# A change to a kernel

A Trainium2 kernel in Tile. Each change is traced through the code before it is run; then its result is given, and at the end why.

## The inputs

From the reference program:

~~~python
kernel_name = 'mk_conv_attn_hybrid_d2_conv_nchw128_f0d9c6'
~~~

The reference program's inputs, by name, type and shape:

~~~text
x: float32 [4, 128, 64, 64]
L0_conv_Wq: float32 [64, 128]
L0_conv_sq: float32 [64]
L0_conv_bq: float32 [64]
L0_conv_Wk: float32 [64, 128]
L0_conv_sk: float32 [64]
L0_conv_bk: float32 [64]
L0_conv_Wvg: float32 [256, 128]
L0_conv_svg: float32 [256]
L0_conv_bvg: float32 [256]
L0_conv_Wp: float32 [128, 128]
L0_conv_sp: float32 [128]
L0_conv_bp: float32 [128]
L1_attn_W: float32 [128, 128]
L1_attn_b: float32 [128]
L1_ffn_W: float32 [128, 128]
L1_ffn_V: float32 [128, 128]
L1_ffn_gamma: float32 [128]
L1_ffn_beta: float32 [128]
~~~

## The kernel

This version passes the check below. Parts that the changes do not touch are left out, as marked.

~~~python
from collections import deque
from contextlib import ExitStack
from functools import partial
import concourse.bass as bass
import concourse.tile as tile
from concourse import mybir
from concourse.masks import make_identity
from concourse._compat import with_exitstack
F32 = mybir.dt.float32
I32 = mybir.dt.int32
AF = mybir.ActivationFunctionType
ALU = mybir.AluOpType
AX = mybir.AxisListType
PSUM = bass.MemoryType.PSUM
DRAM = bass.MemoryType.DRAM
P = 128
B, C, N = 4, 128, 4096
DQ = 64
SCALE = DQ ** -0.5
GROUP = 4
NT = N // P
EPS_GN, EPS_LN, EPS_BN = 1e-5, 1e-5, 1e-5
QB = 512
NB = N // QB
NQ = QB // P
PAIRS = NT // 2
LAG = 2
SHIFT = 48.0
L, W = 32, 10
G = N // L
GB = QB // L
DEN_LO, DEN_HI = 2.0**-60, 2.0**100
TOL = 2.0**-18
SQ, BQ, SK, BK, SG, BG, GAMMA, BETA = range(8)
# ... lines 35 to 43 left out
):
# ... lines 45 to 47 left out
    const = ctx.enter_context(tc.tile_pool(name="const", bufs=1))
    dram = ctx.enter_context(tc.tile_pool(name="dram", bufs=1, space=DRAM))
    wxs_d = dram.tile([B, P, L // 2, G, 2], F32, name="wxs_d")
    t_d = dram.tile([B, NB, P, 4, NQ, 32], F32, name="t_d")
    turn_d = [dram.tile([P, QB], F32, name=f"turn{i}_d") for i in range(8)]
    t2_d = dram.tile([B, C, N], F32, name="t2_d")
    wx_d = dram.tile([B, C, N], F32, name="wx_d")
    w = const.tile([P, 8 * P], F32, name="w")
    w_q, w_k, w_v, w_g, w_p, w_a, w_f, v_t = (w[:, bass.ts(i, P)] for i in range(8))
    par = const.tile([P, 8], F32, name="par")
    bpc = const.tile([P, 1], F32, name="bpc")
    bc = const.tile([P, 4, P], F32, name="bc")
    def load():
        nc.sync.dma_start(w, wts)
        nc.sync.dma_start(par, cols)
        for i in (0, 1):
            nc.sync.dma_start(bc[:, i, :], rows[i, :].partition_broadcast(P))
        nc.sync.dma_start(bpc, rows[3:4, :].rearrange("a p -> p a"))
        for i in (2, 3):
            nc.sync.dma_start(bc[:, i, :], rows[i, :].partition_broadcast(P))
    def col(i):
        return par[:, i : i + 1]
    ident = const.tile([P, P], F32, name="ident")
    make_identity(nc, ident)
    gavg = const.tile([P, P], F32, name="gavg")
# ... lines 73 to 82 left out
    quart = const.tile([P, P], F32, name="quart")
# ... lines 84 to 94 left out
    own = const.tile([P, 4], F32, name="own")
    nc.vector.tensor_reduce(own, ident.rearrange("p (a i) -> p a i", a=4), AX.X, ALU.add)
    mhalf = const.tile([P, NQ], F32, name="mhalf")
    nc.gpsimd.memset(mhalf, -0.5)
    ones = const.tile([P, 1], F32, name="ones")
    nc.gpsimd.memset(ones, 1.0)
    shift = const.tile([P, 1], F32, name="shift")
    nc.gpsimd.memset(shift, -SHIFT)
    w_vs, w_ps = w_v, w_p
    par2 = const.tile([P, 2], F32, name="par2")
    def scales():
        nc.vector.tensor_mul(w_v, w_v, bc[:, 0, :])
        nc.vector.tensor_mul(w_p, w_p, bc[:, 2, :])
        nc.vector.tensor_scalar(par2, par[:, SG : BG + 1], 0.5, None, ALU.mult)
    def shifts():
        nc.vector.tensor_scalar(bpc, bpc, -1.0, None, ALU.add)
    def inv_sqrt(dst, var, eps):
        n = dst.shape[1]
        nc.gpsimd.tensor_scalar(dst, var, eps, None, ALU.add)
        nc.gpsimd.tensor_tensor(dst, dst, mhalf[:, :n], ALU.pow)
    par_ok = const.tile([P, 4], F32, name="par_ok")
# ... lines 116 to 121 left out
    with ExitStack() as st:
        ps = st.enter_context(tc.tile_pool(name="ps_f", bufs=1, space=PSUM))
        bad = const.tile([1, 1], I32, name="bad")
        n_ok = ps.tile([1, 1], F32, tag="f", name="n_ok")
# ... lines 126 to 134 left out
class Work:
    def __init__(self):
        self.now = 0
        self.chains = []
    def __len__(self):
        return len(self.chains)
    def add(self, tasks, behind=1, alone=False, first=False):
        before = [c for c in self.chains if not c["alone"]]
        chain = dict(
            tasks=deque(tasks), ready=self.now + tasks[0][0], count=0, behind=behind, alone=alone,
            before=before[-1] if before and not alone and not first else None,
        )
        self.chains.insert(0 if first else len(self.chains), chain)
    def may(self, c):
        b = c["before"]
        if c["ready"] > self.now:
            return False
        if b is None or not b["tasks"]:
            return True
        return c["behind"] is not None and b["count"] > c["count"] + c["behind"]
    def step(self, c):
        task = c["tasks"].popleft()[1]
        c["count"] += 1
        if c["tasks"]:
            c["ready"] = self.now + c["tasks"][0][0]
        else:
            self.chains.remove(c)
        task()
    def run(self):
        for c in self.chains:
            if self.may(c):
                self.step(c)
                return True
        return False
    def force(self):
        self.step(self.chains[0])
# ... lines 171 to 173 left out
):
    nc = tc.nc
    keep_ctx = ExitStack()
    keep = keep_ctx.enter_context(tc.tile_pool(name="keep", bufs=1))
    bn_st = keep.tile([P, B * NB, 6], F32, name="bn_st")
    den_all = keep.tile([P, 2 * B * NT], F32, name="den_all")
    mv = keep.tile([P, 2], F32, name="bn_mv")
    gain = keep.tile([P, 1], F32, name="gain")
    bias = keep.tile([P, 1], F32, name="bias")
    first_y = keep.tile([P, 1], F32, name="first_y")
    half = keep.tile([P, 1], F32, name="half")
    nc.gpsimd.memset(half, 0.5)
    first_bias = keep.tile([P, 1], F32, name="first_bias")
    with ExitStack() as st:
        big = st.enter_context(tc.tile_pool(name="big", bufs=1))
        ep = st.enter_context(tc.tile_pool(name="ep", bufs=4))
        accp = st.enter_context(tc.tile_pool(name="accp", bufs=1))
        work = st.enter_context(tc.tile_pool(name="work", bufs=1))
        stat = st.enter_context(tc.tile_pool(name="stat", bufs=4))
        ps_o = keep_ctx.enter_context(tc.tile_pool(name="ps_o", bufs=3, space=PSUM))
        ps_m = keep_ctx.enter_context(tc.tile_pool(name="ps_m", bufs=1, space=PSUM))
        scores_ctx = ExitStack()
        ps_s = scores_ctx.enter_context(tc.tile_pool(name="ps_s", bufs=2, space=PSUM))
        ahead: deque = deque()
        pending = Work()
        def nothing():
            if ahead:
                ahead.popleft()()
        done = set()
        def flush(until=None):
            while pending and until not in done:
                pending.force()
        def attention(score_mm, bias, scale, weigh, finish, need):
            fifo: deque = deque()
            o = None
            def pop():
                nonlocal o
                n, p, e, acc = fifo.popleft()
                if p == 0:
                    o = None
                o = weigh(o, n, p, e)
                if p == PAIRS - 1:
                    finish(n, o, acc)
            for n in range(NB):
                acc = first = None
                for p in range(PAIRS):
                    need(n, p)
                    ps = ps_s.tile([P, 2, QB], F32, tag="s", name="ps")
# ... lines 222 to 224 left out
                    e = ep.tile([P, 2, QB], F32, tag="e", name="e")
# ... lines 226 to 228 left out
                    elif p == 1:
                        acc = accp.tile([P, 2, QB], F32, tag="acc", name="acc", bufs=2)
                        nc.vector.tensor_tensor(acc, first, e, ALU.add)
                    else:
                        nc.vector.tensor_tensor(acc, acc, e, ALU.add)
                    fifo.append((n, p, e, acc))
                    if len(fifo) > LAG:
                        pop()
                        if p == 0:
                            pop()
                    if ahead:
                        ahead.popleft()()
                    else:
                        pending.run()
                    pending.now += 1
            while fifo:
                pop()
        def halves(lhsT, rhs):
            cols = rhs.shape[-1]
            m = ps_s.tile([P, 2, QB], F32, tag="s", name="m2")
            for r in range(2):
                rs = bass.ts(r, DQ)
                nc.tensor.matmul(m[:, r, :cols], lhsT=lhsT[rs], rhs=rhs[rs], start=True, stop=True)
            return m[:, 0, :cols], m[:, 1, :cols]
        def turn_out(blocks, dst):
            d = work.tile([P, 4, NQ, 32], F32, tag="d", name="d", bufs=2)
            turned = nc.vector.transpose(d.rearrange("q a j i -> q j a i"), blocks)
            if n_moves == 1:
                tc.keep_in_program_order(turned)
            for f in range(4):
                nc.sync.dma_start(
                    dst.rearrange("(a i) m -> i a m", a=4)[:, :, bass.ts(f, P)],
                    d[bass.ts(f, 32)].rearrange("i a j k -> i a (j k)"),
                )
        def move(blocks, dst):
            nonlocal n_moves
            via = turn_d[n_moves % len(turn_d)]
            n_moves += 1
            turn_out(blocks, via)
            nc.sync.dma_start(dst, via)
        n_moves = 0
        def layernorm(src, dst):
            mv = stat.tile([P, NQ, 2], F32, tag="mv", name="mv")
            rstd = stat.tile([P, NQ], F32, tag="rstd", name="rstd")
            sums: deque = deque()
            for j in range(NQ):
                s6 = stat.tile([P, 6], F32, tag="s6", name="s6")
                nc.vector.bn_stats(s6, src[j])
                sums.append((mv[:, j, :], s6))
                if j > 0:
                    nc.vector.bn_aggr(*sums.popleft())
            nc.vector.bn_aggr(*sums.popleft())
            inv_sqrt(rstd, mv[:, :, 1], EPS_LN)
            for j in range(NQ):
                nc.vector.tensor_scalar(
                    dst[j], src[j], mv[:, j, 0:1], rstd[:, j : j + 1],
                    ALU.subtract, ALU.mult,
                )
        def tiles(t):
            return [t[:, :, j, :] for j in range(NQ)]
        def flat(t):
            return t.rearrange("q p j i -> q (p j i)")
        def quarters(t):
            return [t[:, j, :].rearrange("q (p i) -> q p i", p=4) for j in range(NQ)]
        def both(first, second):
            def run():
                first()
                second()
            return run
        def prepare(b, bank):
            nxt = keep.tile([P, 4 * N], F32, tag="next", name="nxt")
# ... lines 300 to 302 left out
            mv = stat.tile([P, 2], F32, tag="gmv", name="gmv", bufs=2)
            dev = stat.tile([P, 3], F32, tag="gdev", name="gdev", bufs=2)
            s6 = stat.tile([P, 8, 6], F32, tag="gs6", name="gs6", bufs=1)
# ... lines 306 to 308 left out
            def stats(i):
                for j in range(2 * i, 2 * i + 2):
                    nc.vector.bn_stats(s6[:, j, :], xg[:, bass.ts(j, 512)])
            def mean():
                nc.vector.bn_aggr(mv, s6.rearrange("p a b -> p (a b)"))
                m = ps_m.tile([P, 1], F32, tag="m", name="gm")
                nc.tensor.matmul(m, lhsT=gavg, rhs=mv[:, 0:1], start=True, stop=True)
                nc.vector.tensor_copy(dev[:, 0:1], m)
                nc.vector.tensor_sub(dev[:, 1:2], mv[:, 0:1], dev[:, 0:1])
                nc.vector.scalar_tensor_tensor(
                    dev[:, 1:2], dev[:, 1:2], dev[:, 1:2], mv[:, 1:2], ALU.mult, ALU.add
                )
            def variance():
                m = ps_m.tile([P, 1], F32, tag="m", name="gv")
                nc.tensor.matmul(m, lhsT=gavg, rhs=dev[:, 1:2], start=True, stop=True)
                nc.vector.tensor_copy(dev[:, 2:3], m)
                inv_sqrt(dev[:, 2:3], dev[:, 2:3], EPS_GN)
            def normalise(i):
                xs = xg[:, bass.ts(i, N // 8)]
                normed = nc.vector.tensor_scalar(
                    xs, xs, dev[:, 0:1], dev[:, 2:3], ALU.subtract, ALU.mult
                )
                if b == 0 and i % 4 > 0:
                    tc.keep_in_program_order(normed)
            def product(ch, m):
                nc.tensor.matmul(m, lhsT=wt["qk"], rhs=xg[:, bass.ts(ch, 512)], start=True, stop=True)
            lo, hi = slice(0, DQ), slice(DQ, P)
            def queries_of(ch, m):
                cs = bass.ts(ch, 512)
                nc.vector.tensor_scalar(
                    q[lo, cs], m[lo, :], par[lo, SQ : SQ + 1], par[lo, BQ : BQ + 1],
                    ALU.mult, ALU.add,
                )
                nc.scalar.activation(
                    q[hi, cs], m[lo, :], AF.Identity, bias=par[lo, BQ : BQ + 1],
                    scale=par[lo, SQ : SQ + 1],
                )
            def keys_of(ch, m, at=slice(0, 512)):
                ks = k[lo if ch < 4 else hi, bass.ts(ch % 4, 512)]
                nc.vector.tensor_scalar(
                    ks[:, at], m[hi, at], par[hi, SK : SK + 1], par[hi, BK : BK + 1],
                    ALU.mult, ALU.add,
                )
            def queries_keys(ch):
                m = bank(False)
                product(ch, m)
                queries_of(ch, m)
                keys_of(ch, m)
# ... lines 357 to 375 left out
            def values(ch):
# ... lines 377 to 387 left out
                nc.scalar.activation(vc, vc, AF.Tanh, scale=0.5)
                nc.vector.tensor_scalar(vc, vc, 0.5, 0.5, ALU.mult, ALU.add)
            def gate(ch):
                cs = bass.ts(ch, 512)
                m = bank(ch % 2 == 0)
                nc.tensor.matmul(m, lhsT=wt["g"], rhs=xg[:, cs], start=True, stop=True)
                nc.scalar.activation(
                    xg[:, cs], m, AF.Tanh, bias=par2[:, 1:2], scale=par2[:, 0:1]
                )
                nc.vector.tensor_scalar(xg[:, cs], xg[:, cs], 0.5, 0.5, ALU.mult, ALU.add)
            norm = [partial(stats, i) for i in range(4)] + [mean, variance]
            chunks = []
# ... lines 400 to 411 left out
        def layer0(b, gate, q, k, v, need):
            h = big.tile([P, NT, C], F32, tag="h", name="h")
            qt = big.tile([P, N], F32, tag="qt", name="qt")
            def score_mm(n, p, half):
                r = bass.ts(half, DQ)
                return k[r, bass.ts(p, P)], q[r, bass.ts(n, QB)]
            def weigh(o, n, p, e):
                if o is None:
                    o = [ps_o.tile([P, QB], F32, tag="o", name=f"o{r}") for r in range(2)]
                for h in range(2):
                    for r in range(2):
                        rs = bass.ts(r, DQ)
                        nc.tensor.matmul(
                            o[r], lhsT=v[rs, p + h * PAIRS, :], rhs=e[rs, h, :],
                            start=(p == 0 and h == 0), stop=(p == PAIRS - 1 and h == 1),
                        )
                return o
            def finish(n, o, acc):
                cs, ts = bass.ts(n, QB), bass.ts(n, NQ)
                og = work.tile([P, QB], F32, tag="og", name="og")
                nc.scalar.copy(og, o[1])
                nc.vector.tensor_tensor(og, o[0], og, ALU.add)
                nc.vector.tensor_tensor(og, og, gate[:, cs], ALU.mult)
                rinv = stat.tile([P, NQ], F32, tag="rinv", name="rinv")
                xb = work.tile([P, QB], F32, tag="xb", name="xb")
                t = work.tile([P, 4, NQ, 32], F32, tag="t", name="t", bufs=2)
                yt = work.tile([P, 4, NQ, 32], F32, tag="h2", name="yt")
                nc.sync.dma_start(xb, x[b, :, cs])
                biased = nc.gpsimd.tensor_scalar(xb, xb, bpc, None, ALU.add)
                if b == 0 and n == 0:
                    tc.keep_in_program_order(biased)
                sub = stat.tile([P, 4, NQ], F32, tag="sub", name="sub", bufs=2)
                def sums():
                    half, blocks = acc[:, 0, :], acc[:, 1, :]
                    nc.vector.tensor_tensor(half, half, blocks, ALU.add)
                    nc.vector.transpose(blocks, half)
                    nc.vector.tensor_reduce(
                        sub, blocks.rearrange("q (f j k) -> q f j k", j=NQ, f=4), AX.X, ALU.add
                    )
                    move(xb.rearrange("c (f j k) -> c j f k", j=NQ, f=4), flat(t))
                def denominators():
                    m0, m1 = halves(quart, sub.rearrange("q f j -> q (f j)"))
                    tot = stat.tile([P, 4, NQ], F32, tag="tot", name="tot", bufs=2)
                    both = tot.rearrange("q f j -> q (f j)")
                    nc.vector.tensor_copy(both, m0)
                    nc.vector.tensor_tensor(both, both, m1, ALU.add)
                    nc.vector.tensor_tensor(
                        tot, tot,
                        own.rearrange("q (f j) -> q f j", j=1).to_broadcast([P, 4, NQ]), ALU.mult,
                    )
                    den = den_all[:, b * NT + n * NQ : b * NT + (n + 1) * NQ]
                    nc.vector.tensor_reduce(den, tot.rearrange("q f j -> q j f"), AX.X, ALU.add)
                    nc.vector.reciprocal(rinv, den)
                def projection():
                    m0, m1 = halves(wt["ps"], og)
                    nc.scalar.copy(og, m1)
                    nc.vector.tensor_tensor(og, m0, og, ALU.add)
                    move(og.rearrange("c (f j k) -> c j f k", j=NQ, f=4), flat(yt))
                def tokens():
                    for j in range(NQ):
                        nc.vector.scalar_tensor_tensor(
                            t[:, :, j, :], yt[:, :, j, :], rinv[:, j : j + 1], t[:, :, j, :],
                            ALU.mult, ALU.add,
                        )
                    nc.sync.dma_start(t_d[b, n], t)
                    layernorm(tiles(t), quarters(h[:, ts, :]))
                    move(h[:, ts, :].rearrange("q j (p i) -> q j p i", p=4), qt[:, cs])
                    hn = h[:, ts, :].rearrange("q j c -> q (j c)")
                    nc.gpsimd.tensor_scalar(hn, hn, 1.0, None, ALU.add)
                    done.add((b, n))
                pending.add([(0, sums), (4, denominators), (2, projection), (4, tokens)], behind=None)
            attention(score_mm, None, SCALE, weigh, finish, need)
            return h, qt
        def layer1(b, h, qt):
            oacc = big.tile([P, NB, QB], F32, tag="oacc", name="oacc")
            dd = big.tile([P, 2, NQ * QB], F32, tag="dd", name="dd")
            tt = big.tile([P, 3, NQ * QB], F32, tag="tt", name="tt")
# ... lines 489 to 496 left out
            def queries(n):
                cs = bass.ts(n, QB)
                m = ps_m.tile([P, QB], F32, tag="m", name="mq")
                moved = qt[:, cs].rearrange("c (p j k) -> c j p k", j=NQ, p=4)
                nc.tensor.matmul(m, lhsT=wt["a"], rhs=moved, start=True, stop=True)
                nc.scalar.copy(qt[:, cs], m)
# ... lines 503 to 520 left out
            def order(n):
                return [0, 1] if b == B - 1 and n == 0 else list(range(n, -1, -1))
            def turns(n, a):
                return a < n and not (b == B - 1 and n == 1)
            def upper(n, a):
                return a == n > 0
            STEPS = [[slice(0, 512), slice(512, 896)], [slice(0, 256), slice(256, 384)]]
            def columns(n, a, i, half, e):
                if upper(n, a):
                    j = 2 * i + half
                    return slice(j * P, QB), e.rearrange("p a b -> p (a b)")[:, STEPS[i][half]]
                return slice(0, QB), e[:, half, :]
            def packed(d, n, a):
                if upper(n, a):
                    return d[:, : 4 * 6 * 32].rearrange("q (f s j) -> q f s j", f=4, s=6)
                return d.rearrange("q (f b k j) -> q f b k j", f=4, b=NQ, k=NQ)
            def turn_tiles(n, a, i, e, d):
                if upper(n, a):
                    flat_e = e.rearrange("p a b -> p (a b)")
                    for at, s in (
                        ((slice(128, 256), slice(0, 1)), (slice(256, 512), slice(1, 4, 2)),
                         (slice(640, 896), slice(2, 5, 2)))
                        if i == 0 else ((slice(128, 256), slice(5, 6)),)
                    ):
                        nc.vector.transpose(
# ... lines 546 to 554 left out
            def send(n, a, d, t, queue, fs):
                size = (6 if upper(n, a) else 16) * 32
                for p in range(4):
                    for f in fs:
                        queue.dma_start(
                            t[bass.ts(f, 32), bass.ts(p, size)], d[bass.ts(p, 32), bass.ts(f, size)]
                        )
            def own_products():
                _, n, t, o = own_turned.popleft()
                assert any(f[0] == n for f in fifo)
                t = t[:, : 4 * 6 * 32].rearrange("q (p s k) -> q p s k", p=4, s=6)
                for j, s in ((3, 3), (2, 1), (1, 0)):
                    nc.tensor.matmul(
                        o[:, : j * P], lhsT=h[:, NQ * n + j, :],
                        rhs=t[:, :, s : s + j, :].rearrange("q p k j -> q k p j"),
                        start=False, stop=False,
                    )
            def direct():
                n, a, i, e, o = fifo.popleft()
                for half in range(2):
                    cols, es = columns(n, a, i, half, e)
                    nc.tensor.matmul(
                        o[:, cols], lhsT=h[:, NQ * a + 2 * i + half, :], rhs=es,
                        start=(a == order(n)[0] and i == 0 and half == 0),
                        stop=(a == order(n)[-1] and i == 1 and half == 1),
                    )
                if a == order(n)[-1] and i == 1:
                    part(n, o)
            def reversed_products():
                _, n, a, t = turned.popleft()
                ot = ps_o.tile([P, QB], F32, tag="o", name="ot")
                for j in range(NQ):
                    nc.tensor.matmul(
                        ot, lhsT=h[:, NQ * n + j, :],
                        rhs=t.rearrange("q (p b k j) -> q b k p j", p=4, b=NQ, k=NQ)[:, j],
                        start=(j == 0), stop=(j == NQ - 1),
                    )
                part(a, ot)
            def part(n, o):
                if n in begun:
                    nc.vector.tensor_tensor(oacc[:, n, :], oacc[:, n, :], o, ALU.add)
                else:
                    nc.vector.tensor_copy(oacc[:, n, :], o)
                begun.add(n)
                parts[n] += 1
                if parts[n] == NB - n - (b == B - 1 and n == 0):
                    finish(n)
            def finish_moved(n):
                cs = bass.ts(n, QB)
                rinv = stat.tile([P, NQ], F32, tag="rinv", name="rinv")
                t = ot = th = None
                def sums():
                    nonlocal t, ot
                    t = work.tile([P, 4, NQ, 32], F32, tag="t", name="t1", bufs=2)
                    nc.sync.dma_start(t, t_d[b, n])
                    ot = work.tile([P, 4, NQ, 32], F32, tag="og", name="otk")
                    move(oacc[:, n, :].rearrange("c (j f k) -> c j f k", j=NQ, f=4), flat(ot))
                def tokens():
                    nonlocal th
                    reciprocals(n, ot.rearrange("q p j i -> q j p i"), AX.XY, rinv)
                    for j in range(NQ):
                        nc.vector.scalar_tensor_tensor(
                            t[:, :, j, :], ot[:, :, j, :], rinv[:, j : j + 1], t[:, :, j, :],
                            ALU.mult, ALU.add,
                        )
                    h2 = work.tile([P, 4, NQ, 32], F32, tag="h2", name="h2m")
                    layernorm(tiles(t), tiles(h2))
                    th = work.tile([P, QB], F32, tag="th", name="thm")
                    move(h2.rearrange("q p j i -> q j p i"), th)
                    turn_out(t.rearrange("q p j i -> q j p i"), t2_d[b, :, cs])
                def inputs():
                    recurrence_inputs(n, th, ps_m.tile([P, QB], F32, tag="m", name="mw"))
                pending.add([(0, sums), (8, tokens), (8, inputs)])
            def reciprocals(n, o, axes, rinv):
                at = (B + b) * NT + n * NQ
                den = den_all[:, at : at + NQ]
                nc.vector.tensor_reduce(den, o, axes, ALU.add)
                nc.vector.tensor_scalar(den, den, 1.0 / C, None, ALU.mult)
                nc.vector.reciprocal(rinv, den)
            def recurrence_inputs(n, th, m):
                nc.tensor.matmul(m, lhsT=wt["f"], rhs=th, start=True, stop=True)
                nc.vector.bn_stats(bn_st[:, b * NB + n, :], m)
                m = m.rearrange("p (g i s) -> p i g s", i=L // 2, s=2)
                if b == B - 1 and n == 0:
                    last_inputs.append(m)
                elif b == B - 1:
                    nc.vector.tensor_copy(wxs[:, :, b, bass.ts(n, GB), :], m)
                else:
                    wx = work.tile([P, L // 2, GB, 2], F32, tag="wx", name="wx")
                    nc.vector.tensor_copy(wx, m)
                    nc.sync.dma_start(wxs_d[b, :, :, bass.ts(n, GB), :], wx)
            def finish(n):
                if b < B - 1 or n >= 4:
                    return finish_moved(n)
                cs = bass.ts(n, QB)
                rinv = stat.tile([P, NQ], F32, tag="rinv", name="rinv")
                t = work.tile([P, 4, NQ, 32], F32, tag="t", name="t1", bufs=2)
                if b == B - 1 and n == 0:
                    one, two = (ep.tile([P, 2, QB], F32, tag="e", name="last") for _ in range(2))
                    h2, t1 = (one[:, r, :].rearrange("q (j c) -> q j c", j=NQ) for r in range(2))
                    th = two[:, 0, :]
                    def bank():
                        return ps_o.tile([P, QB], F32, tag="o", name="ml")
                else:
                    h2 = work.tile([P, NQ, C], F32, tag="h2", name="h2")
                    th = work.tile([P, QB], F32, tag="th", name="th")
                    t1 = work.tile([P, NQ, C], F32, tag="og", name="t1b")
                    def bank():
                        return ps_m.tile([P, QB], F32, tag="m", name="m1")
                nc.sync.dma_start(t, t_d[b, n])
                def tokens():
                    m = bank().rearrange("q (j c) -> q j c", j=NQ)
                    for j in range(NQ):
                        nc.tensor.transpose(m[:, j, :], oacc[:, n, bass.ts(j, P)], ident)
                    if b == B - 1 and n == 0:
                        take_banks()
                    reciprocals(n, m, AX.X, rinv)
                    for j in range(NQ):
                        nc.vector.scalar_tensor_tensor(
                            t1[:, j, :].rearrange("q (p i) -> q p i", p=4),
                            m[:, j, :].rearrange("q (p i) -> q p i", p=4), rinv[:, j : j + 1],
                            t[:, :, j, :], ALU.mult, ALU.add,
                        )
                    layernorm(quarters(t1), quarters(h2))
                def result():
                    turn_out(t1.rearrange("q j (p i) -> q j p i", p=4), t2_d[b, :, cs])
                def turn():
                    m = bank()
                    for j in range(NQ):
                        nc.tensor.transpose(m[:, bass.ts(j, P)], h2[:, j, :], ident)
                    nc.scalar.copy(
                        th.rearrange("c (p j k) -> c j p k", j=NQ, p=4),
                        m.rearrange("c (j p k) -> c j p k", j=NQ, p=4),
                    )
                    result()
                def inputs():
                    recurrence_inputs(n, th, bank())
                if b == B - 1 and n == 0:
                    pending.add([(0, tokens)], first=True)
                    pending.add([(0, turn), (0, inputs)])
                elif b == B - 1 and n == 1:
                    pending.add([(0, tokens), (4, turn), (2, inputs)])
                elif b == B - 1 and n < 4:
                    pending.add([(0, tokens), (2, turn), (2, inputs)])
                else:
                    pending.add([(0, tokens), (8, turn), (2, inputs)])
            for n in [NB - 2, NB - 1] + list(range(NB - 3, -1, -1)):
                o = None
# ... lines 703 to 705 left out
                for a in order(n):
                    if turns(n, a) or upper(n, a):
                        d = dd[:, n_turned % 2]
                        t = tt[:, n_turned % 3]
                        n_turned += 1
                    for i in range(2):
                        ps = ps_s.tile([P, 2, QB], F32, tag="s", name="ps")
                        e = ep.tile([P, 2, QB], F32, tag="e", name="e")
                        if a == n == 0 and i == 1:
                            quarter(n, ps, e, before)
                        else:
                            width = 0
                            for half in range(2):
# ... lines 719 to 729 left out
                            )
                            if turns(n, a) or upper(n, a):
                                turn_tiles(n, a, i, e, packed(d, n, a))
                        if unsent:
                            unsent.popleft()()
                        before = e
                        if o is None:
                            o = ps_o.tile([P, QB], F32, tag="o", name="o")
                        if n == NB - 2 and i == 0 and a > 0:
                            queries(a - 1)
                        elif n == NB - 2 and a == 0 and i == 1:
                            flush((b, NB - 1))
                            queries(NB - 1)
                        fifo.append((n, a, i, e, o))
                        clock += 1
                        if own_turned and own_turned[0][0] <= clock:
                            own_products()
                        if len(fifo) > LAG:
                            direct()
                            if a == order(n)[0] and i == 0:
                                direct()
                        if turned and turned[0][0] <= clock:
                            reversed_products()
                        if not pending.run():
                            nothing()
                        pending.now += 2
                    if turns(n, a) or upper(n, a):
                        own = 3 if upper(n, a) else 2
                        send(n, a, d, t, nc.sync, range(own))
                        for f in range(own, NQ):
                            unsent.append(partial(send, n, a, d, t, nc.scalar, (f,)))
                    if upper(n, a):
                        own_turned.append((clock + 3, n, t, o))
                    elif turns(n, a):
                        turned.append((clock + 4, n, a, t))
            while unsent:
                unsent.popleft()()
# ... lines 767 to 770 left out
            for _ in turned:
                pending.add([(0, reversed_products)], alone=True)
        HB = B // 2
        banks = [[None] * 3 for _ in range(2)]
        last_inputs = []
        ordered = ExitStack()
        def mark(m, cols):
            nc.tensor.matmul(
                m[:, :cols], lhsT=ident, rhs=bc.rearrange("p a c -> p (a c)")[:, :cols],
                start=True, stop=True, skip_group_check=True,
            )
        def take_banks():
            scores_ctx.close()
            ps_r = keep_ctx.enter_context(tc.tile_pool(name="ps_r", bufs=1, space=PSUM))
            for i in (1, 2):
                for r in range(2):
                    banks[r][i] = ps_r.tile([P, QB], F32, tag=f"r{r}{i}", name="ps_r")
            banks[0][0] = ps_o.tile([P, QB], F32, tag="o", name="ps_r")
            banks[1][0] = ps_m.tile([P, QB], F32, tag="m", name="ps_r")
            for r in range(2):
                for i in range(3):
                    mark(banks[r][i], HB * G)
            busy(4)
        def busy(times):
            for _ in range(times):
                mark(banks[0][0], QB)
        def own_bank(_):
            return ps_m.tile([P, 512], F32, tag="m", name="mp")
        def first_bank(spare):
            return ps_o.tile([P, QB], F32, tag="o", name="po") if spare else own_bank(spare)
        parts0, norm, chunks, gates = prepare(0, first_bank)
        load()
        def warm(cols):
            m = ps_o.tile([P, QB], F32, tag="o", name="warm")
            nc.tensor.matmul(
                m[:, :cols], lhsT=ident, rhs=parts0[0][:, 1536 : 1536 + cols], start=True, stop=True
            )
# ... lines 808 to 823 left out
        def need(n, p):
            if n == 0:
                while p // 4 > 0 and n_ahead - len(ahead) < 4 * (p // 4):
                    ahead.popleft()()
        for b in range(B):
# ... lines 829 to 834 left out
            else:
                wxs = keep.tile([P, L // 2, B, G, 2], F32, tag="next", name="wxs")
# ... lines 837 to 850 left out
        nc.scalar.activation(first_y, shift, AF.Sigmoid)
        nc.vector.bn_aggr(mv, bn_st.rearrange("p a b -> p (a b)"))
        inv_sqrt(gain, mv[:, 1:2], EPS_BN)
        nc.vector.tensor_copy(wxs[:, :, B - 1, :GB, :], last_inputs[0])
        nc.vector.tensor_add(first_bias, of_half, col(BETA))
        nc.vector.tensor_mul(gain, gain, col(GAMMA))
        nc.vector.tensor_mul(bias, mv[:, 0:1], gain)
        nc.vector.tensor_sub(first_bias, first_bias, bias)
        nc.vector.tensor_sub(bias, col(BETA), bias)
    with ExitStack() as st:
        scan = st.enter_context(tc.tile_pool(name="scan", bufs=1))
        t2 = scan.tile([P, B, N], F32, name="t2s")
        for b in range(B):
            nc.sync.dma_start(t2[:, b, :], t2_d[b])
        y = scan.tile([P, L // 2, B, G, 2], F32, name="y")
        state = scan.tile([P, B, G + 1], F32, name="state")
# ... lines 867 to 869 left out
        def bank(k, s):
            return banks[s][k % 3][:, : HB * G].rearrange("p (b g) -> p b g", g=G)
        def at(tile_, i, bs):
            return tile_[:, i // 2, bs, :, i % 2]
        def preload(k):
            if k < len(steps):
                for s, bs in enumerate(halves):
                    nc.vector.tensor_scalar(bank(k, s), at(wxs, steps[k], bs), gain, None, ALU.mult)
# ... lines 878 to 908 left out
        ok = scan.tile([P, 2, 2 * B * NT], F32, name="ok")
# ... lines 910 to 913 left out
        gap = scan.tile([P, B, G - 1], F32, name="gap")
# ... lines 915 to 920 left out
def general(tc, x, out, t2_d, wx_d, weights, col, par, bc, ident, gavg, inv_sqrt):
    nc = tc.nc
    w_q, w_k, w_vs, w_g, w_ps, w_a, w_f, v_t = weights
    QB = 256
    NQ = QB // P
    NB = N // QB
    KC = 1024
    NC = N // KC
    CS = 256
    LS = 128
    ctx = ExitStack()
    keep = ctx.enter_context(tc.tile_pool(name="gkeep", bufs=1))
    bn_st = keep.tile([P, B * NB, 6], F32, name="gbn_st")
    with ExitStack() as st:
        big = st.enter_context(tc.tile_pool(name="g_big", bufs=1))
        pp = st.enter_context(tc.tile_pool(name="g_pp", bufs=14))
        ptp = st.enter_context(tc.tile_pool(name="g_ptp", bufs=3))
        work = st.enter_context(tc.tile_pool(name="g_work", bufs=2))
        stat = st.enter_context(tc.tile_pool(name="g_stat", bufs=8))
        ps_s = st.enter_context(tc.tile_pool(name="g_ps_s", bufs=2, space=PSUM))
        ps_t = st.enter_context(tc.tile_pool(name="g_ps_t", bufs=2, space=PSUM))
        ps_o = st.enter_context(tc.tile_pool(name="g_ps_o", bufs=1, space=PSUM))
        ps_m = st.enter_context(tc.tile_pool(name="g_ps_m", bufs=1, space=PSUM))
        pending: deque = deque()
        def pop():
            if pending:
                pending.popleft()()
        def flush():
            while pending:
                pop()
        def attention(score_mm, scale, v, key_tile, finish):
            def scores(n, s):
                mx = stat.tile([P, NC], F32, tag="mx", name="mx")
                ls = stat.tile([P, NC], F32, tag="ls", name="ls")
                chunks = []
                for c in range(NC):
                    ps = ps_s.tile([P, 2, 512], F32, tag="s", name="ps")
# ... lines 958 to 960 left out
                    p = pp.tile([P, KC], F32, tag="p", name="p")
# ... lines 962 to 967 left out
                nmax = stat.tile([P, 1], F32, tag="nmax", name="nmax")
# ... lines 969 to 973 left out
                rinv = stat.tile([P, 1], F32, tag="rinv", name="rinv")
# ... lines 975 to 977 left out
            def weigh(o, probs, s, alone):
                pairs = [(c, j) for c in (2 * s, 2 * s + 1) for j in range(0, KC // P, 2)]
                ready: deque = deque()
                def products():
                    c, j, pt = ready.popleft()
                    for i in range(2):
                        nc.tensor.matmul(
                            o, lhsT=v[:, key_tile(c, j + i), :], rhs=pt[:, i, :],
                            start=(c == 0 and j + i == 0),
                            stop=(c == NC - 1 and j + i == KC // P - 1),
                        )
                for m, (c, j) in enumerate(pairs):
                    tp = ps_t.tile([P, 2, QB], F32, tag="t", name="tp")
# ... lines 991 to 995 left out
                    pt = ptp.tile([P, 2, QB], F32, tag="pt", name="pt")
# ... lines 997 to 1008 left out
            for n in range(NB + 1):
                now = []
                for s in range(NQ):
                    if n < NB:
                        now.append(scores(n, s))
                    if before is not None:
                        if s == 0:
                            o = ps_o.tile([P, QB], F32, tag="o", name="o")
# ... lines 1017 to 1020 left out
        def layernorm(src, dst):
            mv = stat.tile([P, NQ, 2], F32, tag="mv", name="mv")
            rstd = stat.tile([P, NQ], F32, tag="rstd", name="rstd")
            for j in range(NQ):
                s6 = stat.tile([P, 6], F32, tag="s6", name="s6")
                nc.vector.bn_stats(s6, src[:, j, :])
                nc.vector.bn_aggr(mv[:, j, :], s6)
            inv_sqrt(rstd, mv[:, :, 1], EPS_LN)
            for j in range(NQ):
                nc.vector.tensor_scalar(
                    dst[:, j, :], src[:, j, :], mv[:, j, 0:1], rstd[:, j : j + 1],
                    ALU.subtract, ALU.mult,
                )
        def group_norm(b):
            xb = big.tile([P, N], F32, tag="x", name="xb")
            for i in range(2):
                nc.sync.dma_start(xb[:, bass.ts(i, N // 2)], x[b, :, bass.ts(i, N // 2)])
            xg = big.tile([P, N], F32, tag="xg", name="xg")
            mv = stat.tile([P, 2], F32, tag="gmv", name="gmv")
            dev = stat.tile([P, 3], F32, tag="gdev", name="gdev")
            def stats():
                s6 = stat.tile([P, 8, 6], F32, tag="gs6", name="gs6", bufs=1)
                for i in range(8):
                    nc.vector.bn_stats(s6[:, i, :], xb[:, bass.ts(i, 512)])
                nc.vector.bn_aggr(mv, s6.rearrange("p a b -> p (a b)"))
            def mean():
                m = ps_m.tile([P, 1], F32, tag="m", name="gm")
                nc.tensor.matmul(m, lhsT=gavg, rhs=mv[:, 0:1], start=True, stop=True)
                nc.vector.tensor_copy(dev[:, 0:1], m)
                nc.vector.tensor_sub(dev[:, 1:2], mv[:, 0:1], dev[:, 0:1])
                nc.vector.scalar_tensor_tensor(
                    dev[:, 1:2], dev[:, 1:2], dev[:, 1:2], mv[:, 1:2], ALU.mult, ALU.add
                )
            def normalise():
                m = ps_m.tile([P, 1], F32, tag="m", name="gv")
                nc.tensor.matmul(m, lhsT=gavg, rhs=dev[:, 1:2], start=True, stop=True)
                nc.vector.tensor_copy(dev[:, 2:3], m)
                inv_sqrt(dev[:, 2:3], dev[:, 2:3], EPS_GN)
                nc.vector.tensor_scalar(
                    xg, xb, dev[:, 0:1], dev[:, 2:3], ALU.subtract, ALU.mult
                )
            return xb, xg, [stats, mean, normalise]
        def project(xg):
            q = big.tile([P, N], F32, tag="q", name="q")
            k = big.tile([P, N // 2], F32, tag="k", name="k")
            v = big.tile([P, NT, P], F32, tag="v", name="v")
            for ch in range(N // 512):
                cs = bass.ts(ch, 512)
                ps = ps_s.tile([P, 2, 512], F32, tag="s", name="pqk")
# ... lines 1070 to 1079 left out
                pv = ps_s.tile([P, 2, 512], F32, tag="s", name="pvg")
# ... lines 1081 to 1097 left out
        def layer0(xb, gate, q, k, v):
            t = big.tile([P, NT, C], F32, tag="t", name="t")
            h = big.tile([P, NT, C], F32, tag="h", name="h")
            qt = big.tile([P, N], F32, tag="qt", name="qt")
            def score_mm(i, c, half):
                r = bass.ts(half, DQ)
                return q[r, bass.ts(i, P)], k[r, bass.ts(c, 512)]
            def key_tile(c, j):
                return (c + 4 * (j // 4)) * 4 + j % 4
            def finish(n, o, rinv):
                cs, ts = bass.ts(n, QB), bass.ts(n, NQ)
                og = work.tile([P, QB], F32, tag="og", name="og")
                nc.vector.tensor_tensor(og, o, gate[:, cs], ALU.mult)
                def tokens():
                    m = ps_m.tile([P, 2 * NQ, P], F32, tag="m", name="mt")
                    for j in range(NQ):
                        nc.tensor.transpose(m[:, j, :], xb[:, bass.ts(n * NQ + j, P)], ident)
                    for j in range(NQ):
                        nc.tensor.matmul(
                            m[:, NQ + j, :], lhsT=og[:, bass.ts(j, P)], rhs=w_ps,
                            start=True, stop=True,
                        )
                    nc.vector.tensor_tensor(
                        t[:, ts, :], m[:, :NQ, :], bc[:, 3:4, :].to_broadcast([P, NQ, P]), ALU.add
                    )
                    for j in range(NQ):
                        tj = t[:, n * NQ + j, :]
                        nc.vector.scalar_tensor_tensor(
                            tj, m[:, NQ + j, :], rinv[j], tj, ALU.mult, ALU.add
                        )
                    layernorm(t[:, ts, :], h[:, ts, :])
                ht = work.tile([P, QB], F32, tag="ht", name="ht")
                def turn():
                    m = ps_m.tile([P, QB], F32, tag="m", name="mh")
                    for j in range(NQ):
                        nc.tensor.transpose(m[:, bass.ts(j, P)], h[:, n * NQ + j, :], ident)
                    nc.scalar.copy(ht, m)
                def queries():
                    m = ps_m.tile([P, QB], F32, tag="m", name="mq")
                    nc.tensor.matmul(m, lhsT=w_a, rhs=ht, start=True, stop=True)
                    nc.vector.tensor_copy(qt[:, cs], m)
                pending.extend([tokens, turn, queries])
            attention(score_mm, SCALE, v, key_tile, finish)
            return t, h, qt
        def layer1(b, t, h, qt):
            def score_mm(i, c, half):
                return qt[:, bass.ts(i, P)], qt[:, bass.ts(2 * c + half, 512)]
            def key_tile(c, j):
                return c * (KC // P) + j
            def finish(n, o, rinv):
                cs, ts = bass.ts(n, QB), bass.ts(n, NQ)
                og = work.tile([P, QB], F32, tag="og", name="oa")
                nc.vector.tensor_copy(og, o)
                h2 = work.tile([P, NQ, C], F32, tag="h2", name="h2")
                th = work.tile([P, 2, QB], F32, tag="th", name="th")
                def tokens():
                    m = ps_m.tile([P, NQ, P], F32, tag="m", name="mt")
                    for j in range(NQ):
                        nc.tensor.transpose(m[:, j, :], og[:, bass.ts(j, P)], ident)
                    for j in range(NQ):
                        tj = t[:, n * NQ + j, :]
                        nc.vector.scalar_tensor_tensor(
                            tj, m[:, j, :], rinv[j], tj, ALU.mult, ALU.add
                        )
                    layernorm(t[:, ts, :], h2)
                def turn():
                    m = ps_m.tile([P, 2, QB], F32, tag="m", name="mh")
                    for j in range(NQ):
                        nc.tensor.transpose(m[:, 0, bass.ts(j, P)], t[:, n * NQ + j, :], ident)
                        nc.tensor.transpose(m[:, 1, bass.ts(j, P)], h2[:, j, :], ident)
                    nc.scalar.copy(th, m)
                    nc.sync.dma_start(t2_d[b, :, cs], th[:, 0, :])
                def inputs():
                    m = ps_m.tile([P, QB], F32, tag="m", name="mw")
                    nc.tensor.matmul(m, lhsT=w_f, rhs=th[:, 1, :], start=True, stop=True)
                    wx = work.tile([P, QB], F32, tag="wx", name="wx")
                    nc.vector.tensor_copy(wx, m)
                    nc.vector.bn_stats(bn_st[:, b * NB + n, :], wx)
                    nc.sync.dma_start(wx_d[b, :, cs], wx)
                pending.extend([tokens, turn, inputs])
# ... lines 1178 to 1190 left out
    scan = ctx.enter_context(tc.tile_pool(name="g_scan", bufs=2))
    ps_r = ctx.enter_context(tc.tile_pool(name="g_ps_r", bufs=2, space=PSUM))
    mv = keep.tile([P, 2], F32, name="gbn_mv")
    nc.vector.bn_aggr(mv, bn_st.rearrange("p a b -> p (a b)"))
    gain = keep.tile([P, 1], F32, name="ggain")
# ... lines 1196 to 1198 left out
    for ck in range(N // CS):
        cs = bass.ts(ck, CS)
        wx = scan.tile([P, B, CS], F32, tag="wx", name="wxc")
        nc.sync.dma_start(wx, wx_d[:, :, cs].rearrange("b h n -> h b n"))
        t2 = scan.tile([P, B, CS], F32, tag="t2", name="t2c")
        nc.sync.dma_start(t2, t2_d[:, :, cs].rearrange("b h n -> h b n"))
        wn = scan.tile([P, CS, B], F32, tag="wn", name="wn")
# ... lines 1206 to 1209 left out
        y = scan.tile([P, CS, B], F32, tag="y", name="y")
        for part in range(CS // LS):
            ps = ps_r.tile([P, LS, B], F32, tag="r", name="ps_r")
# ... lines 1213 to 1227 left out
def kernel(**inputs):
# ... lines 1229 to 1256 left out
    for name, a in given.items():
        a = _np.ascontiguousarray(a)
        arrays[f"in_{name}_dram"] = a
        args.append(nc.dram_tensor(f"in_{name}_dram", a.shape, _mybir.dt.from_np(a.dtype), kind="ExternalInput").ap())
    args.append(nc.dram_tensor("out_0_dram", (B, C, N), F32, kind="ExternalOutput").ap())
# ... lines 1262 to 1266 left out
~~~

## The check

Each version is built for the chip and then run in the instruction-level simulator with its race detector on. The run must end, and the outputs must be finite and agree with the reference within bounds. A version can fail by a data race, a semaphore race, a deadlock, NaN or inf, wrong values, a read of memory that it has not written, or a refusal by the build. The simulator fills memory that was never written with NaN and refuses most reads of bytes that still belong to an earlier tile. Tile gives a tile its slot at its first write; tiles of one tag take their slots in the order in which the code first writes them, while other ready work may be reordered; a deadlock over slots is found when the kernel is built. The race detector takes semaphore waits and drains, with what follows from them, as order. Queue order serves between TensorE's matmuls and transposes, except in the row-tile case below; on another engine it does not order a compute instruction's write after an earlier compute instruction's read, whatever the distance. It also counts as data races, when nothing orders them, two engines on one PSUM bank and 32-partition quadrant, reads included; two matmuls from different row tiles of one tiling mode into one bank and quadrant; and two Pool instructions in which different Q7 cores both read or both write the same 16 partitions, the cores being counted from each operand's start partition. A wait on an engine's compute instruction covers its earlier compute instructions. Most reads of SBUF or PSUM bytes last written under another tensor's name are refused, padding included.

## Change 1, to the kernel above

~~~diff
--- before.py
+++ after.py
@@ -268,6 +268,8 @@
             nc.sync.dma_start(dst, via)
         n_moves = 0
         def layernorm(src, dst):
+            statistics(src)(dst)
+        def statistics(src):
             mv = stat.tile([P, NQ, 2], F32, tag="mv", name="mv")
             rstd = stat.tile([P, NQ], F32, tag="rstd", name="rstd")
             sums: deque = deque()
@@ -279,11 +281,13 @@
                     nc.vector.bn_aggr(*sums.popleft())
             nc.vector.bn_aggr(*sums.popleft())
             inv_sqrt(rstd, mv[:, :, 1], EPS_LN)
-            for j in range(NQ):
-                nc.vector.tensor_scalar(
-                    dst[j], src[j], mv[:, j, 0:1], rstd[:, j : j + 1],
-                    ALU.subtract, ALU.mult,
-                )
+            def scaled(dst):
+                for j in range(NQ):
+                    nc.vector.tensor_scalar(
+                        dst[j], src[j], mv[:, j, 0:1], rstd[:, j : j + 1],
+                        ALU.subtract, ALU.mult,
+                    )
+            return scaled
         def tiles(t):
             return [t[:, :, j, :] for j in range(NQ)]
         def flat(t):
@@ -602,7 +606,7 @@
             def finish_moved(n):
                 cs = bass.ts(n, QB)
                 rinv = stat.tile([P, NQ], F32, tag="rinv", name="rinv")
-                t = ot = th = None
+                t = ot = th = scaled = None
                 def sums():
                     nonlocal t, ot
                     t = work.tile([P, 4, NQ, 32], F32, tag="t", name="t1", bufs=2)
@@ -610,21 +614,24 @@
                     ot = work.tile([P, 4, NQ, 32], F32, tag="og", name="otk")
                     move(oacc[:, n, :].rearrange("c (j f k) -> c j f k", j=NQ, f=4), flat(ot))
                 def tokens():
-                    nonlocal th
+                    nonlocal scaled
                     reciprocals(n, ot.rearrange("q p j i -> q j p i"), AX.XY, rinv)
                     for j in range(NQ):
                         nc.vector.scalar_tensor_tensor(
                             t[:, :, j, :], ot[:, :, j, :], rinv[:, j : j + 1], t[:, :, j, :],
                             ALU.mult, ALU.add,
                         )
+                    scaled = statistics(tiles(t))
+                def normalised():
+                    nonlocal th
                     h2 = work.tile([P, 4, NQ, 32], F32, tag="h2", name="h2m")
-                    layernorm(tiles(t), tiles(h2))
+                    scaled(tiles(h2))
                     th = work.tile([P, QB], F32, tag="th", name="thm")
                     move(h2.rearrange("q p j i -> q j p i"), th)
                     turn_out(t.rearrange("q p j i -> q j p i"), t2_d[b, :, cs])
                 def inputs():
                     recurrence_inputs(n, th, ps_m.tile([P, QB], F32, tag="m", name="mw"))
-                pending.add([(0, sums), (8, tokens), (8, inputs)])
+                pending.add([(0, sums), (8, tokens), (2, normalised), (6, inputs)])
             def reciprocals(n, o, axes, rinv):
                 at = (B + b) * NT + n * NQ
                 den = den_all[:, at : at + NQ]
@@ -644,7 +651,7 @@
                     nc.vector.tensor_copy(wx, m)
                     nc.sync.dma_start(wxs_d[b, :, :, bass.ts(n, GB), :], wx)
             def finish(n):
-                if b < B - 1 or n >= 4:
+                if b < B - 1 or n >= 3:
                     return finish_moved(n)
                 cs = bass.ts(n, QB)
                 rinv = stat.tile([P, NQ], F32, tag="rinv", name="rinv")
@@ -759,7 +766,7 @@
                         for f in range(own, NQ):
                             unsent.append(partial(send, n, a, d, t, nc.scalar, (f,)))
                     if upper(n, a):
-                        own_turned.append((clock + 3, n, t, o))
+                        own_turned.append((clock + (4 if n > 1 else 3), n, t, o))
                     elif turns(n, a):
                         turned.append((clock + 4, n, a, t))
             while unsent:
~~~

### Trace

1. The diff, in order.
 - `layernorm` becomes `statistics(src)(dst)`. `mv` and `rstd` (stat tags, 4 slots each) now live until the returned `scaled` runs.
 - `finish_moved` gains `scaled` and a task `normalised`. This takes over tag `h2` ("h2m"), tag `th` ("thm"), the move and `turn_out`. The chain becomes `[(0, sums), (8, tokens), (2, normalised), (6, inputs)]`, four tasks where there were three.
 - `finish`: `n >= 4` becomes `n >= 3`, so block 3 of the last batch is moved.
 - `own_turned`: clock +4 instead of +3 for n > 1. This touches `tt` and the bank `o`.

2. Does `scaled` read the right names? `statistics` closes over its own `mv`, `rstd` and `src`. `nonlocal scaled` in `tokens` binds the variable that `normalised` calls, and `th` is set in `normalised` before `inputs` reads it. Engines and operands are unchanged, and `layernorm` still issues the same instructions in the same order. Names are settled.

3. Can `own_products` come too late for its bank? Number the layer 1 clocks as n=6: 1-14, n=7: 15-30, n=5: 31-42, n=4: 43-52, n=3: 53-60, n=2: 61-66, n=1: 67-70. For n=2 the upper block ends at clock 62, so the product comes at 66. There `fifo` still holds n=2 entries, so the assert holds. The matmul with `stop=True` for (a=0, i=1) comes at 67. For n=1 the delay stays 3: 68+3=71, issued before the two `direct()` calls of that clock. The start matmul of (a=n, i=0) is issued two clocks after its entry, before either.

4. Is `tt` overwritten before the later read? `t = tt[:, n_turned % 3]`. With an a-block ending at c, the next ones end at c+2, c+4 and c+6, and only the last reuses the slot. Its `send` follows clock c+6, and the product reads at c+4. The remaining send (f=3) is popped from `unsent` at c+1. This hunk closes.

5. How do the chains interleave now? `may` allows a task when the chain before it is finished, or when `b["count"] > c["count"] + c["behind"]`, with behind=1. Formerly "count > 2" on a moved chain meant all three tasks, `inputs` included. Now count 3 means that `sums`, `tokens` and `normalised` have run, with `inputs` still outstanding. Every single-slot tag that spans `normalised` to `inputs` needs a check against the follower's second task, which needs count > 2.

6. Moved followed by moved. The follower's `sums` (count 0) may run after the leader's `tokens`, before its `normalised`. It takes the other of two `t` slots, and `og`, whose leader tile was last read in `tokens`. The follower's `tokens` needs leader count 3, and uses `rinv`, `mv`, `rstd` and `s6` with four slots each. The follower's `normalised` (count 2) needs leader count > 3, that is, finished; so `th` and `h2` are not taken too early. This pairing closes.

7. Moved followed by unmoved: in the last batch, n=3 (Y) followed by n=2 (Z). Z is `[(0, tokens), (2, turn), (2, inputs)]`. Its `turn` has count 1 and so needs Y.count > 2, which holds right after Y's `normalised`. Question: can Z.turn be issued before Y.inputs? The clocks decide.

8. When does each block finish? At the first step of the next n, `fifo` holds three entries and two `direct()` calls run, because `a == order(n)[0] and i == 0`. So `part(3, o)` falls at clock 61 and `part(2, o)` at 67. The reversed parts for these blocks come earlier: for n=3, a=2, ready at about 56+4=60. So finish(3) is called at 61 and finish(2) at 67.

9. Chain 4 by hand: finish(4) at 53, `sums` 53, `tokens` 57 (8 units at 2 a clock), `normalised` 58, `inputs` 61. At 61 it is first in the list and takes the run. Chain Y then has `sums` 62, `tokens` 66, `normalised` 67 and `inputs` ready at 70 (6 units). Z is added at 67, before `pending.run()`. At 67 Y.normalised runs, being first in the list. At 68 Y.inputs is not ready, and Z.tokens may run (3 > 0+1). At 69 Z.turn is ready (2 units), 3 > 1+1 holds, and Y.inputs is still not ready, so Z.turn runs. At 70 Y.inputs runs.

10. Does this depend on one tick? If Y.sums had run at 61, `normalised` would be at 66, Z.tokens at 67, Z.turn at 68 and Y.inputs at 69: the same order. A later Y only makes Z already waiting, and then the sequence is normalised at s, Z.tokens s+1, Z.turn s+2, Y.inputs s+3. Finish(3) cannot precede 61, so no earlier case arises.

11. Slots for that order. Y.normalised first writes `thm`: `work.tile([P, QB], F32, tag="th", name="thm")`, in a pool of bufs=1. Its reader is the matmul `rhs=th` in Y.inputs. Z.turn does `m = bank()`, which is `ps_m.tile(..., tag="m", name="m1")` with bufs=1, transposes into it, then `nc.scalar.copy(th..., m...)`. That copy is the first write of Z's `th`, same tag, one slot, so it waits for `thm` to be released by Y's matmul. Y's matmul is the first write of `ps_m.tile(..., tag="m", name="mw")`, same single slot as Z's `m1`, written after `m1` in code. So it waits for the release of `m1`, whose reader is the copy.

12. Can reordering break the cycle? The copy needs `th`, held until the "mw" matmul; that matmul needs `m`, held until the copy. Tiles of one tag are first written in code order, so "mw" cannot overtake "m1". Both tags have exactly one slot. `QB` columns of F32 fill one bank each, and no other bank serves these names, since `bank()` for n=2 is `ps_m`. The cycle stands on every schedule.

13. Before the change, a follower's `turn` after a moved chain needed count 3 of 3, so `inputs` had already been issued and `th` and `m` were free in order. That agrees with the passing version.

14. Remaining place: `h2`. Z.tokens first writes it at 68, after Y's "h2m" at 67, whose reader, the transpose, is issued in the same task. No second cycle is seen there. The left-out lines of `quarter` and `turn_tiles` do not schedule chains in any printed call; the finding rests on printed lines only.

15. Weighing: the delayed `own_products`, the split layer norm and the moved-to-moved pairs close. The pair n=3, n=2 of the last batch forms a slot cycle over `th` and `m`, certain in code order and found at build time, ahead of any run. The forecast is a deadlock.

Verdict before the run: it deadlocks (chance of passing: 5 in 100).

### Result

The version deadlocked.

~~~text
DeadlockException: Deadlock detected!
Tile th_15788 (needed by I-15886, InstTensorCopy from kernel.py::692) is waiting for a slot of tag 'th' (without tag= or offset=, a tile's tag is its name) of pool 'work' (bufs=1); all of that tag's slots are held by thm_15796.
Tile mw_15906 (needed by I-15907, InstMatmult from kernel.py::642) is waiting for a slot of tag 'm' of pool 'ps_m' (bufs=1); all of that tag's slots are held by m1_15881.
If the tiles on a line above must be live at the same time, raise bufs= for their tag or give some of them another tag.
  line 1269, in kernel: with _tile.TileContext(nc) as tc:
~~~

## Trying a fix

Steps 9 to 12 found this: th_15788 and m1_15881 belong to block 2's `turn`, thm_15796 and mw_15906 to block 3's chain. A repair can issue block 3's `inputs` before that `turn`; shortening its gap does so without delaying the later chains.

~~~diff
--- before.py
+++ after.py
@@ -632,5 +632,5 @@
                 def inputs():
                     recurrence_inputs(n, th, ps_m.tile([P, QB], F32, tag="m", name="mw"))
-                pending.add([(0, sums), (8, tokens), (2, normalised), (6, inputs)])
+                pending.add([(0, sums), (8, tokens), (2, normalised), (4, inputs)])
             def reciprocals(n, o, axes, rinv):
                 at = (B + b) * NT + n * NQ
~~~

With `normalised` at clock s, block 2's `turn` comes at s+2 at the earliest, when block 3's `inputs` is ready and first in the list. Recounted: block 4 `inputs` 60, block 3 61, 65, 66, 68, block 2 67, 69, 70, block 1 71, 73, 74. So `ps_m` is free before `take_banks` after clock 74. The risk is a fault in the delayed `own_products` that the deadlock hid; the printed lines show none. Chance of passing: 87 in 100.

The patched version passed the check.

The run confirms that block 3's `inputs`, issued before block 2's `turn`, ends the deadlock; it was not run on a chip. The patch cures the fault and keeps the rest of the change, giving up two units of the gap before every moved `inputs`, which is one clock in `layer1`. `may` still permits the bad order, so the delays protect it. That `take_banks` comes after clock 74 follows from the printed loop, which ends with the last two entries still in `fifo`; how they are taken out stands in left-out lines.

## Why change 1 failed

The deciding rule is the stated Tile rule that tiles of one tag are first written in code order. With one buffer per tag, code order alone decides whether two tags can be held crosswise. In the kernel before the change, count 3 of a moved chain meant that all three tasks had been issued, so the follower's `turn` found `inputs` already issued.

On a chip. The build stops while the instructions are being ordered, so no program exists and nothing reaches a chip.

The trace in hindsight. The forecast was right. Step 9 decided it with the order 67, 68, 69, 70, and steps 11 and 12 closed the cycle. A recount agrees: block 3 finishes at 61 and block 2 at 67, with two units of `now` per clock.

Step 3's delayed `own_products` and step 4's reuse of `tt` stand unchanged in the patched version, so the check accepts both there. Step 6's moved-to-moved pairs also pass there, with delays 8, 2 and 4. Step 10's recount shows that one tick does not matter with a gap of 6; with a gap of 4 `inputs` is ready at the earliest clock of `turn`, and its chain stands first in the list.

To carry over. When a task in a chain gated by completed-task counts is split, recompute what each count now guarantees for every kind of follower, and run the clocks for pairs that share two tags whose slots can all be held at once, here `th` and `m` with one slot each.
